# A change to a kernel

A Trainium2 kernel in raw Bass. Each change is traced through the code before it is run; then its result is given, and at the end why.

## The inputs

The reference program's inputs, by name, type and shape:

~~~text
x: float32 [8, 256, 256]
ctx_1024: float32 [8, 120, 256]
mask_BxSxS2_bk1: bool [8, 256, 120]
L0_xattn_Wq: float32 [256, 1024]
L0_xattn_bq: float32 [1024]
L0_xattn_Wk: float32 [256, 1024]
L0_xattn_bk: float32 [1024]
L0_xattn_Wv: float32 [256, 1024]
L0_xattn_bv: float32 [1024]
L0_xattn_Wo: float32 [1024, 256]
L0_xattn_bo: float32 [256]
L0_ffn_Wg: float32 [256, 8]
L0_ffn_W1: float32 [8, 256, 1024]
L0_ffn_b1: float32 [8, 1024]
L0_ffn_W2: float32 [8, 1024, 256]
L0_ffn_b2: float32 [8, 256]
L0_ffn_Ws1: float32 [256, 1024]
L0_ffn_bs1: float32 [1024]
L0_ffn_Ws2: float32 [1024, 256]
L0_ffn_bs2: float32 [256]
~~~

## The kernel

This version passes the check below. Parts that the changes do not touch are left out, as marked.

~~~python
import concourse.bass as bass
from concourse import mybir
from contextlib import ExitStack
F32 = mybir.dt.float32
F32R = mybir.dt.float32r
BF16 = mybir.dt.bfloat16
I32 = mybir.dt.int32
U32 = mybir.dt.uint32
U8 = mybir.dt.uint8
ALU = mybir.AluOpType
ACT = mybir.ActivationFunctionType
AX = mybir.AxisListType
def xattn_moe_kernel(nc, x, ctx_in, mask, wq, bq, wk, bk, wv, bv, wo, bo,
                     wg, w1, b1, w2, b2, ws1, bs1, ws2, bs2, out):
    B, S, C = x.shape
# ... lines 16 to 18 left out
    P = 128
    KC = C // P
    PAIRS = HD // P
    TILES = B * S // P
    GB = 2
    G = B // GB
    GT = TILES // G
    QT = S // P
    GW = GT * P
# ... lines 28 to 31 left out
    NE = wg.shape[1]
    F = w1.shape[2]
    NF = F // P
    TE = TILES * NE
    NBLK = 2 * TILES + NE - 1
# ... lines 37 to 45 stand in the diff
    es = ExitStack()
    with es:
        def sem(name):
            return es.enter_context(nc.semaphore(name))
        def sb(name, shape, dt, stack=es):
# ... lines 51 to 63 stand in the diff
        wq_lo, wq_hi = sb("wq_lo", [P, WCOLS], F32R, w), sb("wq_hi", [P, WCOLS], F32R, w)
        wo_lo, wo_hi = sb("wo_lo", [P, WCOLS], F32R, w), sb("wo_hi", [P, WCOLS], F32R, w)
        w.close()
        wv_raw, _wv = sb("wv_raw", [P, WCOLS], F32), sb("wv_rest", [P, WCOLS], F32)
        wk_raw, _wk = sb("wk_raw", [P, WCOLS], F32), sb("wk_rest", [P, WCOLS], F32)
        wq_raw, w1b1 = sb("wq_raw", [P, WCOLS], F32), sb("w1b1", [P, WCOLS], F32)
        wo_raw, w1b3 = sb("wo_raw", [P, WCOLS], F32), sb("w1b3", [P, WCOLS], F32)
        aT_hi = sb("aT_hi", [P, PAIRS, GW], F32R)
        aT_lo = sb("aT_lo", [P, PAIRS, GW], F32R)
        xT_hi = sb("xT_hi", [P, KC, GW], F32R)
        xT_lo = sb("xT_lo", [P, KC, GW], F32R)
        xg = sb("xg", [P, GT, C], F32)
        bias_t = sb("bias_t", [P, NBIAS], F32)
        brows = sb("brows", [NBIAS, P], F32)
        bo_bc = sb("bo_bc", [P, C], F32)
# ... lines 79 to 85 stand in the diff
        l2 = sb("l2", [2 * NE, GW], F32)
        stats = sb("stats", [P, GT, 6], F32)
        mv = sb("mv", [P, GT, 2], F32)
# ... lines 89 to 102 left out
        ones8 = sb("ones8", [P, NE], F32)
# ... lines 104 to 107 left out
        AHEAD = 8
# ... lines 109 to 111 left out
        w2s = nc.dram_tensor("w2s", (2 * NE * P, NF * C), F32, kind="Internal").ap()
        slots = nc.dram_tensor("slots", (NBLK * P, ROW), F32, kind="Internal").ap()
# ... lines 114 to 123 left out
        qh = sb("qh", [P, 2, GW], F32, a)
# ... lines 125 to 127 left out
        a.close()
        z.close()
        zs = ExitStack()
        zs_front = sb("zs_front", [P, (2 * (G - 1) - 1) * KC * GW], F32, zs)
# ... lines 132 to 144 stand in the diff
        rm = {n: sb("rm_" + n, [P, TILES], F32, am) for n in ("m", "sum", "rs", "m1", "t1", "m2", "t2", "den", "rden", "w1", "w2", "p1", "p2")}
        assign = sb("assign", [P, NE, TILES], BF16, am)
        inc = sb("inc", [P, NE, TILES], F32, am)
        pos = sb("pos", [P, NE, TILES], F32, am)
        falling = sb("falling", [P, NE], F32, am)
# ... lines 150 to 159 stand in the diff
        zm.close()
        ps = ExitStack()
        def pb(name):
            return ps.enter_context(nc.psum_tensor(name, [P, 512], F32))
        bank_q, bank_k, bank_m, bank_o = pb("bank_q"), pb("bank_k"), pb("bank_m"), pb("bank_o")
        bank_s = [pb("bank_s0"), pb("bank_s1")]
# ... lines 166 to 180 stand in the diff
        ctx_v = ctx_in.rearrange("b k c -> k b c")
        out_f = out.rearrange("b s c -> (b s) c")
# ... lines 183 to 185 left out
        PIECES = []
        quarters = lambda t, h: t[:, :].rearrange("p (k n) -> p k n", k=KC)[:, :, h * HALF // 2:(h + 1) * HALF // 2]
        for name, h, part in (("k", 0, 2), ("q", 0, 2), ("v", 0, 1), ("v", 1, 1), ("q", 1, 2), ("k", 1, 2), ("q", 1, 1), ("k", 1, 1)):
            src, homes = {"q": (wq, (wq_raw, wq_lo, wq_hi)), "k": (wk, (wk_raw, wk_lo, wk_hi)), "v": (wv, (wv_raw, wv_lo, wv_hi))}[name]
            width = HALF // part
# ... lines 191 to 197 stand in the diff
        NP = NF * C // CW
        w2_cols = lambda half, c: w2s[(half * NE + c // NP) * P:(half * NE + c // NP + 1) * P, c % NP * CW:(c % NP + 1) * CW]
# ... lines 200 to 202 left out
        b1_all = bias_t[:, 3 * PAIRS + NF:].rearrange("p (e f) -> p e f", e=NE)
        def x_banks(g):
            return bank_q, bank_k if g else bank_o
# ... lines 206 to 209 left out
        def three(o, st, mo, first, last):
            nc.tensor.matmul(o, st(0), mo(0), start=first, stop=False)
            nc.tensor.matmul(o, st(0), mo(1), start=False, stop=False)
            return nc.tensor.matmul(o, st(1), mo(0), start=False, stop=last)
# ... lines 214 to 217 left out
        def wait_normalized(eng, stat):
            for g in range(G):
                if ln1_stat(g) == stat:
                    eng.wait_ge(s["ln1"], GT * (g + 1))
# ... lines 222 to 233 left out
        with nc.Block() as block:
            @block.sync
            def _(sp):
                def load_piece(i):
                    src, raw, _, _ = PIECES[i]
# ... lines 239 to 277 left out
                sp.dma_start(slots.rearrange("(b p) n -> p b n", p=P), padrow[:, :].rearrange("p (a n) -> p a n", a=1)
                             .broadcast_to([P, NBLK, ROW])).then_inc(s["padded"], 16)
                for n in range(N):
# ... lines 281 to 286 left out
                    if n == N - PAIRS:
                        sp.wait_ge(s["vp"], 4 * G)
                        sp.dma_start(cols(wv_raw, F), rows_v(ws1)).then_inc(s["ws1_in"], 16)
                sp.wait_ge(s["qk_k"], N)
# ... lines 291 to 306 stand in the diff
                for part in range(NF // W2_PART):
                    load_expert(0, part)
                sp.wait_ge(s["yp"], G * GT)
                store(3)
                def landed(e, part):
# ... lines 312 to 322 stand in the diff
                sp.wait_ge(s["outst"], 16 * G)
            @block.gpsimd
            def _(pool):
                pool.dma_start(bo_bc[:, :], bo.rearrange("(a n) -> a n", a=1).broadcast_to([P, C])).then_inc(s["bo_in"], 16)
                pool.dma_start(bs2_bc[:, :], bs2.rearrange("(a n) -> a n", a=1).broadcast_to([P, C])).then_inc(s["bs2_in"], 16)
                def rsqrt(stat):
                    pool.wait_ge(s["dv_ag"], stat * GT + GT)
                    nc.gpsimd.tensor_tensor(vareps[:, :], mv[:, :, 1], epst[:, :], ALU.add).then_inc(s["ve"], 1)
# ... lines 331 to 334 left out
                    nc.gpsimd.tensor_tensor(mneg[:, :], mv[:, :, 0], mone[:, :], ALU.mult).then_inc(s["dv_ms"], 1)
                    pool.wait_ge(s["dv_ms"], stat + 1)
                    pool.wait_ge(s["dv_rs"], stat + 1)
                    nc.gpsimd.tensor_tensor(nbias[:, :], mneg[:, :], rstd[:, :], ALU.mult).then_inc(s["dv_nb"], 1)
                def add_row(dst, src, row, done):
                    nc.gpsimd.tensor_tensor(dst, src, row[:, :].rearrange("p (a c) -> p a c", a=1).broadcast_to([P, 2, C]),
                                            ALU.add).then_inc(s[done], 1)
# ... lines 342 to 361 left out
                    nc.gpsimd.tensor_copy(ph[:, c % 2, :], praw[:, c % 2, :]).then_inc(s["p_hi"], 1)
                    pool.wait_ge(s["p_hi"], c + 1)
                    nc.gpsimd.tensor_tensor(pl[:, c % 2, :], praw[:, c % 2, :], ph[:, c % 2, :].bitcast(F32), ALU.subtract).then_inc(s["p_lo"], 1)
# ... lines 365 to 425 left out
                def hidden_lo(n):
                    pool.wait_ge(s["h_hi"], n + 1)
                    nc.gpsimd.tensor_tensor(hT_lo[:, n % NF, :], sh[:, n % 2, :], hT_hi[:, n % NF, :].bitcast(F32),
                                            ALU.subtract).then_inc(s["h_lo_pool"], 1)
# ... lines 430 to 433 left out
                pool.wait_ge(s["placed"], 1)
                pool.wait_ge(s["half"], 2)
                pool.wait_ge(s["padded"], 16)
                for t in range(TILES):
                    for c in range(2):
                        nc.gpsimd.indirect_dma_start(
                            out=slots, out_offset=bass.IndirectOffsetOnAxis(ap=place[:, c, t:t + 1].bitcast(U32), axis=0),
                            in_=xrows[:, t, :], in_offset=None).then_inc(s["scat"], 16)
# ... lines 442 to 457 stand in the diff
                def sums(tile, tiles):
                    for t in tiles:
# ... lines 460 to 467 left out
                def normalize(tile, done, stat, dst, tiles=range(GT)):
                    dve.wait_ge(s["dv_rs"], stat + 1)
                    for t in tiles:
                        nc.vector.tensor_scalar(dst(t), tile(t), mv[:, t, 0:1], rstd[:, t:t + 1],
                                                ALU.subtract, ALU.mult).then_inc(s[done], 1)
                def piece_lo(i):
                    dve.wait_ge(s["w_hi"], i + 1)
                    _, raw, low, high = PIECES[i]
                    nc.vector.tensor_tensor(low, raw, high.bitcast(F32), ALU.subtract).then_inc(s["w_lo"], 1)
                def add_mask(g):
# ... lines 478 to 480 left out
                    nc.vector.tensor_scalar(maskb[:, :, :], masku[:, :, :],
                                            MASKED, None, ALU.mult).then_inc(s["mb"], 1)
# ... lines 483 to 616 left out
                def link(ins):
                    steps[0] += 1
                    ins.then_inc(s["rdve"], 1)
                    dve.wait_ge(s["rdve"], steps[0])
                def over(v, n):
                    return v.rearrange("p (t a) -> p t a", a=1).broadcast_to([P, v.shape[1], n])
# ... lines 623 to 647 left out
                link(nc.vector.tensor_reduce(rm["sum"][:, :], rt["p"][:, :, :], AX.X, ALU.add))
# ... lines 649 to 666 left out
                link(nc.vector.tensor_tensor(rm["w1"][:, :], rm["m1"][:, :], rm["rden"][:, :], ALU.mult))
# ... lines 668 to 671 left out
                def shared_sum(g):
                    for t in range(GT):
# ... lines 674 to 677 left out
                        nc.vector.scalar_tensor_tensor(out=xa, in0=bank_d[t][:, 0:C], scalar=SHARED, in1=xa,
                                                       op0=ALU.mult, op1=ALU.add).then_inc(s["ysum"], 1)
                shared_sum(0)
                dve.wait_ge(s["rpre"], 1)
                pre = bank_m[:, 0:TE].rearrange("p (e t) -> p e t", t=TILES)
                tot = bank_m[:, TE:2 * TE].rearrange("p (e t) -> p e t", t=TILES)
                flat1 = lambda v: v.rearrange("p e t -> p (e t)")
                link(nc.vector.tensor_tensor_scan(flat1(inc[:, :, :]), flat1(reset[:, :, :]), bank_m[:, TE:2 * TE], 0.0, ALU.mult, ALU.add))
# ... lines 686 to 709 stand in the diff
                        if n >= POOL_LO:
# ... lines 711 to 745 stand in the diff
                row = 0
                for v in (bq, bk, bv, bs1):
# ... lines 748 to 752 left out
                def piece_hi(i, part=slice(None)):
                    act.wait_ge(wraw_in[i], 16)
                    nc.scalar.activation(PIECES[i][3][:, part, :], PIECES[i][1][:, part, :], ACT.Copy).then_inc(s["w_hi"], 1)
                def x_turned(g):
                    for k in range(KC):
                        act.wait_ge(s["xt"], g * KC + k + 1)
                        nc.scalar.activation(xT_hi[:, k, :], x_banks(g)[k][:, :], ACT.Copy).then_inc(s["xt_hi"], 1)
                def c_turned(g):
                    act.wait_ge(s["ct"], g + 1)
                    nc.scalar.activation(cT_hi[:, :, :], bank_m[:, 0:KC * GB * SK], ACT.Copy).then_inc(s["ct_hi"], 1)
                def values(g, h):
                    act.wait_ge(s["vp"], 4 * g + 2 * h + 1)
                    nc.scalar.activation(vals[:, 0, h * 512:(h + 1) * 512], (bank_m, bank_t[0])[h][0:SK, :], ACT.Copy).then_inc(s["v_act"], 1)
# ... lines 766 to 779 left out
                def exps(n):
                    for h in range(2):
# ... lines 782 to 784 left out
                        for t in range(GT):
                            st = (slice(None), n % 2, h, slice(t, t + 1))
                            last = nc.scalar.activation(pr[:, n % 2, h, t, :], bank_s[h][:, t * SK:(t + 1) * SK], ACT.Exp,
                                                        bias=nmax[st], accum_out=ssum[st])
# ... lines 789 to 813 left out
                for n in range(N):
# ... lines 815 to 829 left out
                    if n == 0:
# ... lines 831 to 836 left out
                        nc.scalar.activation(wg_hl[:, :, 0:NE], wg_raw[:, :, :], ACT.Copy).then_inc(s["wg_in"], 1)
# ... lines 838 to 852 left out
                    if g + 1 == G and 2 <= p < 6:
                        shared_hi("ws1", wv_raw, wv_hi, p - 2)
                a_hi(N - 2)
# ... lines 856 to 861 stand in the diff
                    if n >= 2:
                        wait_h_lo(act, n - 2)
                    nc.scalar.activation(sh[:, n % 2, :], bank_s[n % 2][:, :], ACT.Silu, bias=bs1c[:, f:f + 1]).then_inc(s["silu"], 1)
                    act.wait_ge(s["silu"], n + 1)
                    if n == 0:
                        act.wait_ge(s["wo_d"], 2 * G)
                    nc.scalar.activation(hT_hi[:, f, :], sh[:, n % 2, :], ACT.Copy).then_inc(s["h_hi"], 1)
# ... lines 869 to 915 stand in the diff
                    pe.wait_ge(s["ln1"], (g + 1) * GT)
                    if g:
# ... lines 918 to 1136 left out
                    nc.tensor.matmul(bank_m[:, TE:2 * TE], onesb[:, :], a_, start=True, stop=True).then_inc(s["rpre"], 1)
# ... lines 1138 to 1154 left out
                for n in range(G * NF):
# ... lines 1156 to 1164 left out
                        logits_turn(G - 1)
                    if n == NF + 1:
                        prefix()
# ... lines 1168 to 1215 stand in the diff
    import numpy as _np
    import concourse.bacc as _bacc
# ... lines 1218 to 1221 left out
    for name in _INS:
        a = _np.ascontiguousarray(inputs[name])
        arrays[f"in_{name}"] = a
        args.append(nc.dram_tensor(f"in_{name}", a.shape, _mybir.dt.from_np(a.dtype), kind="ExternalInput").ap())
# ... lines 1226 to 1230 left out
~~~

## The check

Each version is built for the chip and then run in the instruction-level simulator with its race detector on. The run must end, and the outputs must be finite and agree with the reference within bounds. A version can fail by a data race, a semaphore race, a deadlock, NaN or inf, wrong values, a read of memory that it has not written, or a refusal by the build. The simulator fills memory that was never written with NaN and refuses most reads of bytes that still belong to an earlier tile.

## Change 1, to the kernel above

~~~diff
--- before.py
+++ after.py
@@ -37,9 +37,22 @@
     NOBODY = B * S
     ROW = C + 9
     MASKED = -1e30
-    U = 4
     XU = 16
-    YW = 3
+    YW = 4
+    NW, NN, WR = TILES, NE - 1, 2 * P
+    SEQ = []
+    for w in range(NW):
+        SEQ.append((True, w))
+        if w >= 3 and w % 2:
+            SEQ.append((False, (w - 3) // 2))
+    NS = len(SEQ)
+    assert NS == NW + NN
+    TILE0 = [sum(2 if w else 1 for w, _ in SEQ[:n]) for n in range(NS + 1)]
+    UNIT0 = [sum(4 if w else 2 for w, _ in SEQ[:n]) for n in range(NS + 1)]
+    SLOT_OF = [n for n in range(NS) for _ in range(TILE0[n], TILE0[n + 1])]
+    ROWS = [r for wide, j in SEQ for r in ((2 * j, 2 * j + 1) if wide else (2 * NW + j,))]
+    WIDE_AT = [n for n in range(NS) if SEQ[n][0]]
+    NARROW_AT = [n for n in range(NS) if not SEQ[n][0]]
     WCOLS = KC * HD
     HALF = HD // 2
     NBIAS = 3 * PAIRS + NF + NE * NF
@@ -51,13 +64,15 @@
             return stack.enter_context(nc.sbuf_tensor(name, shape, dt))
         ident = sb("ident", [P, P], F32)
         identb = sb("identb", [P, P], BF16)
-        xall = sb("xall", [P, TILES, C], F32)
+        xl = ExitStack()
+        xall = sb("xall", [P, TILES, C], F32, xl)
+        xl.close()
+        hh_lo = sb("hh_lo", [P, 2, 4, 512], F32R)
         r = ExitStack()
         xrows = sb("xrows", [P, TILES, ROW], F32, r)
         r.close()
-        hh_hi = sb("hh_hi", [P, 2, NF, P], F32R)
-        hh_lo = sb("hh_lo", [P, 2, NF, P], F32R)
-        _xr = sb("xrows_rest", [P, TILES * ROW - 4 * NF * P], F32)
+        hh_hi = sb("hh_hi", [P, 2, 4, 512], F32R)
+        _xr = sb("xrows_rest", [P, TILES * ROW - 2 * 4 * 512], F32)
         w = ExitStack()
         wv_lo, wv_hi = sb("wv_lo", [P, WCOLS], F32R, w), sb("wv_hi", [P, WCOLS], F32R, w)
         wk_lo, wk_hi = sb("wk_lo", [P, WCOLS], F32R, w), sb("wk_hi", [P, WCOLS], F32R, w)
@@ -79,7 +94,7 @@
         bs2_bc = sb("bs2_bc", [P, C], F32)
         padrow = sb("padrow", [P, ROW], F32)
         startsi = sb("startsi", [P, NE], I32)
-        ebi = sb("ebi", [P, 2, NBLK], I32)
+        ebi = sb("ebi", [P, 2, NS], I32)
         lg = sb("lg", [P, TILES, NE], F32)
         wg_raw = sb("wg_raw", [P, KC, NE], F32)
         wg_hl = sb("wg_hl", [P, KC, 2 * NE], F32R)
@@ -132,13 +147,13 @@
         praw = sb("praw", [P, 2, CW], F32, zs)
         zs.close()
         zm = ExitStack()
-        hbT = sb("hbT", [P, 2, NF, P], F32, zm)
+        hbT = sb("hbT", [P, 4, 512], F32, zm)
         b2_bc = sb("b2_bc", [P, NE, C], F32, zm)
-        xsT = sb("xsT", [P, 2, KC, P], F32, zm)
+        xsn = sb("xsn", [P, KC, P], F32, zm)
         yb = sb("yb", [P, 2, C], F32, zm)
         yw = sb("yw", [P, YW, C], F32, zm)
         b1_col = sb("b1_col", [P, 2, NF], F32, zm)
-        zrest = sb("zrest", [P, 2 * (G - 1) * KC * GW - 2 * NF * P - NE * C - 2 * KC * P - (2 + YW) * C - 2 * NF], F32, zm)
+        zrest = sb("zrest", [P, 2 * (G - 1) * KC * GW - 4 * 512 - NE * C - KC * P - (2 + YW) * C - 2 * NF], F32, zm)
         am = ExitStack()
         xs = sb("xs", [P, XU, ROW], F32, am)
         rt = {n: sb("rt_" + n, [P, TILES, NE], F32, am) for n in ("d", "p", "eq", "oh1", "oh2", "p2", "tmp")}
@@ -150,10 +165,11 @@
         blockno = sb("blockno", [P, NBLK], F32, am)
         cnti = sb("cnti", [P, NE], I32, am)
         blocks = sb("blocks", [P, NE], F32, am)
-        ends = sb("ends", [P, NE], F32, am)
-        starts = sb("starts", [P, NE], F32, am)
-        cmpb = sb("cmpb", [P, NBLK, NE - 1], F32, am)
-        ebf = sb("ebf", [P, NBLK], F32, am)
+        rs = {n: sb("rs_" + n, [P, NE], F32, am) for n in ("pairs", "odd", "pairs_in", "odd_in", "fits", "wide", "wide_in", "wide_end", "wide_at",
+                                                           "have", "narrow", "narrow_in", "narrow_at", "rows", "first", "jump")}
+        room = sb("room", [P, 1], F32, am)
+        cmpb = sb("cmpb", [P, NS, NE - 1], F32, am)
+        ebf = sb("ebf", [P, NS], F32, am)
         place = sb("place", [P, 2, TILES], I32, am)
         nop = sb("nop", [P, 1], F32, am)
         am.close()
@@ -166,15 +182,15 @@
         bank_t = [pb("bank_t0"), pb("bank_t1")]
         ps.close()
         bank_d = [bank_q, bank_k, bank_t[0], bank_t[1]]
-        bank_h, bank_x, bank_y = bank_s, bank_o, bank_m
+        bank_u, bank_x, bank_y = bank_s + bank_t, bank_o, [bank_m, bank_q]
         names = """pad padded ve brow_in b_t biased bo_in bq_s xg_front xg_in mask_in ctx_in w_hi w_lo w_lo_pool wg_in wg_s bs2_in bs2_s const zeros iot
                    ln1 xbo xt ct xt_hi xt_lo ct_hi ct_lo vp v_act v_dve mb qk_q qk_k q_s k_s
                    sc mx ex rc nrm tp pt pv a_hi a_lo wo_d x2 ln2 dv_st dv_ag dv_rs dv_ms dv_nb
                    ztp z_hi z_lo lg2 l2_s lgt lgc xb2 ws1_in ws2_in ws1_hi ws1_lo ws2_hi ws2_lo hp silu h_hi h_lo_pool h_lo_dve yp half ysum outst
-                   rexp rdve rpre scat placed ebready b2in we_in0 we_in1 we_ready xsT_p xsT_c g1 b1_c hsilu hh_hi_s hh_lo_s p_in0 p_in1 p_hi p_lo p_hi_out p_lo_out g2 yadd yw_s added nopped""".split()
+                   rexp rdve rpre scat placed ebready b2in we_in0 we_in1 we_ready xsT_p xsT_h xsT_l w1_hi w1_lo w1n_in w2n_in g1 b1_c hsilu hh_hi_s hh_lo_s g2w p_in0 p_in1 p_hi p_lo p_hi_out p_lo_out g2 yadd yw_s added nopped""".split()
         s = {n: sem(n) for n in names}
         wraw_in = [sem(f"wraw_in{i}") for i in range(9)]
-        w1_in = [sem(f"w1_in{i}") for i in range(U)]
+        w1_in = [sem(f"w1_in{i}") for i in range(2)]
         xs_in = [sem(f"xs_in{i}") for i in range(XU)]
         x_v = x.rearrange("b (t p) c -> p (b t) c", p=P)
         m_v = mask.rearrange("b (t p) k -> p (b t) k", p=P)
@@ -191,7 +207,21 @@
             PIECES.append((rows_v(src)[:, :, h * width:(h + 1) * width],) + tuple((halves, quarters)[part - 1](t, h) for t in homes))
         PIECES.append((rows_v(wo),) + tuple(t[:, :].rearrange("p (k n) -> p k n", n=C) for t in (wo_raw, wo_lo, wo_hi)))
         cols = lambda t, n: t[:, :].rearrange("p (k n) -> p k n", n=n)
-        w1_home = [t[:, :].rearrange("p (k f) -> p k f", k=KC) for t in (wq_raw, w1b1, wo_raw, w1b3)]
+        w1_raw, w1_low, w1_high = ([cols(t, F) for t in ts] for ts in ((wq_raw, wo_raw), (wq_lo, wo_lo), (wq_hi, wo_hi)))
+        w1n = cols(wv_raw, F)
+        w2n_hi, w2n_lo = cols(wk_hi, C), cols(wk_lo, C)
+        xsT_hi, xsT_lo = (v[:, :, :].rearrange("p k n -> p (k n)").rearrange("p (r k n) -> p r k n", r=2, k=KC) for v in (xT_hi, xT_lo))
+        def load_w1(eng, w):
+            e = eng.value_load(ebi[0:1, 0, w:w + 1], min_val=0, max_val=NE - 1)
+            eng.dma_start(w1_raw[w % 2], w1[bass.ds(e, 1), :, :].rearrange("a (k p) n -> p (a k) n", p=P)).then_inc(w1_in[w % 2], 16)
+        def load_w1n(eng, j):
+            e = eng.value_load(ebi[0:1, 0, NW + j:NW + j + 1], min_val=0, max_val=NE - 1)
+            eng.dma_start(w1n, w1[bass.ds(e, 1), :, :].rearrange("a (k p) n -> p (a k) n", p=P)).then_inc(s["w1n_in"], 16)
+        def load_w2n(eng, j):
+            e = eng.value_load(ebi[0:1, 0, NW + j:NW + j + 1], min_val=0, max_val=NE - 1)
+            for half, home in enumerate((w2n_hi, w2n_lo)):
+                part = w2s[half * NE * P:(half + 1) * NE * P, :].rearrange("(e p) n -> e p n", p=P)
+                eng.dma_start(home.bitcast(F32), part[bass.ds(e, 1), :, :].rearrange("a p (f c) -> p (a f) c", c=C)).then_inc(s["w2n_in"], 16)
         hT_hi, hT_lo = aT_hi, aT_lo
         w2_hi, w2_lo = (v[:, :, :].rearrange("p a n -> p (a n)").rearrange("p (r f c) -> p r f c", r=2, f=NF) for v in (aT_hi, aT_lo))
         ph, pl = zg_hi[:, G - 2, :, :], zg_lo[:, G - 2, :, :]
@@ -291,16 +321,15 @@
                 sp.dma_start(cols(wk_raw, C), rows_v(ws2)).then_inc(s["ws2_in"], 16)
                 store(0)
                 sp.wait_ge(s["ebready"], 1)
-                for i in range(U):
-                    e = sp.value_load(ebi[0:1, 0, i:i + 1], min_val=0, max_val=NE - 1)
-                    sp.dma_start(w1_home[i], w1[bass.ds(e, 1), :, :].rearrange("a (k p) n -> p (a k) n", p=P)).then_inc(w1_in[i], 16)
+                for w in range(2):
+                    load_w1(sp, w)
                 store(1)
                 sp.wait_ge(s["hp"], 3 * NF)
                 sp.dma_start(b2_bc[:, :, :], b2.rearrange("(a e) c -> a e c", a=1).broadcast_to([P, NE, C])).then_inc(s["b2in"], 16)
                 store(2)
                 sp.wait_ge(s["scat"], 2 * TILES * 16)
-                for i in range(AHEAD):
-                    sp.dma_start(xs[:, i, :], slots[i * P:(i + 1) * P, :]).then_inc(xs_in[i], 16)
+                for q in range(AHEAD):
+                    sp.dma_start(xs[:, q, :], slots[ROWS[q] * P:(ROWS[q] + 1) * P, :]).then_inc(xs_in[q], 16)
                 sp.wait_ge(s["half"], G)
                 sp.wait_ge(s["p_hi_out"], 16 * NPIECES)
                 sp.wait_ge(s["p_lo_out"], 16 * NPIECES)
@@ -312,11 +341,14 @@
                     sp.wait_ge(s[("we_in0", "we_in1")[part % 2]], 32 * (e * STEPS // 2 + part // 2 + 1))
                 for e in range(NE):
                     if e >= 2:
-                        sp.wait_ge(s["g2"], 1 + sp.value_load(startsi[0:1, e - 1:e], min_val=0, max_val=NBLK))
+                        sp.wait_ge(s["g2w"], 1 + sp.value_load(startsi[0:1, e - 1:e], min_val=0, max_val=NW))
                     for part in range(STEPS if e else 0):
                         if part >= 2:
                             landed(e, part - 2)
                         load_expert(e, part)
+                    if e == 1:
+                        load_w1n(sp, 0)
+                        load_w2n(sp, 0)
                     for part in (STEPS - 2, STEPS - 1):
                         landed(e, part)
                     sp.sem_inc(s["we_ready"], 1)
@@ -442,16 +474,17 @@
                 nc.gpsimd.memset(nop[:, :], 0.0).then_inc(s["nopped"], 1)
                 last_token = pool.to_reg(B * S - 1)
                 pool.wait_ge(s["outst"], 16 * G)
-                for i in range(NBLK):
-                    pool.wait_ge(s["yw_s"], i + 1)
-                    if i:
-                        pool.wait_ge(s["added"], 16 * i)
-                    pool.wait_ge(s["nopped"], i + 1)
-                    nc.gpsimd.tensor_tensor(nop[:, :], nop[:, :], nop[:, :], ALU.add).then_inc(s["nopped"], 1)
-                    nc.gpsimd.indirect_dma_start(
-                        out=out_f, out_offset=bass.IndirectOffsetOnAxis(ap=xs[:, i % XU, C:C + 1].bitcast(U32), axis=0),
-                        in_=yw[:, i % YW, :], in_offset=None, bounds_check=last_token, oob_is_err=False,
-                        compute_op=ALU.add).then_inc(s["added"], 16)
+                for n in range(NS):
+                    for q in range(TILE0[n], TILE0[n + 1]):
+                        pool.wait_ge(s["yw_s"], q + 1)
+                        if n:
+                            pool.wait_ge(s["added"], 16 * TILE0[n])
+                        pool.wait_ge(s["nopped"], q + 1)
+                        nc.gpsimd.tensor_tensor(nop[:, :], nop[:, :], nop[:, :], ALU.add).then_inc(s["nopped"], 1)
+                        nc.gpsimd.indirect_dma_start(
+                            out=out_f, out_offset=bass.IndirectOffsetOnAxis(ap=xs[:, q % XU, C:C + 1].bitcast(U32), axis=0),
+                            in_=yw[:, q % YW, :], in_offset=None, bounds_check=last_token, oob_is_err=False,
+                            compute_op=ALU.add).then_inc(s["added"], 16)
                 pool.wait_ge(s["added"], 16 * NBLK)
             @block.vector
             def _(dve):
@@ -686,24 +719,56 @@
                 link(nc.vector.tensor_scalar(cnti[:, :], inc[:, :, TILES - 1], float(P - 1), None, ALU.add))
                 link(nc.vector.tensor_scalar(cnti[:, :], cnti[:, :], 7, None, ALU.arith_shift_right))
                 link(nc.vector.tensor_copy(blocks[:, :], cnti[:, :]))
-                link(nc.vector.tensor_tensor_scan(ends[:, :], ones8[:, :], blocks[:, :], 0.0, ALU.mult, ALU.add))
-                link(nc.vector.tensor_tensor(starts[:, :], ends[:, :], blocks[:, :], ALU.subtract))
+                R = {n: v[:, :] for n, v in rs.items()}
+                def running(out, v):
+                    link(nc.vector.tensor_tensor_scan(out, ones8[:, :], v, 0.0, ALU.mult, ALU.add))
+                link(nc.vector.tensor_scalar(cnti[:, :], cnti[:, :], 1, None, ALU.arith_shift_right))
+                link(nc.vector.tensor_copy(R["pairs"], cnti[:, :]))
+                link(nc.vector.scalar_tensor_tensor(out=R["odd"], in0=R["pairs"], scalar=-2.0, in1=blocks[:, :], op0=ALU.mult, op1=ALU.add))
+                running(R["pairs_in"], R["pairs"])
+                running(R["odd_in"], R["odd"])
+                link(nc.vector.tensor_scalar(room[:, :], rs["pairs_in"][:, NE - 1:NE], -1.0, float(NW), ALU.mult, ALU.add))
+                link(nc.vector.tensor_tensor(R["fits"], room[:, :].broadcast_to([P, NE]), R["odd_in"], ALU.is_ge))
+                link(nc.vector.tensor_tensor(R["fits"], R["fits"], R["odd"], ALU.mult))
+                link(nc.vector.tensor_tensor(R["wide"], R["pairs"], R["fits"], ALU.add))
+                running(R["wide_in"], R["wide"])
+                link(nc.vector.tensor_scalar(R["wide_end"], R["wide_in"], float(NW), None, ALU.min))
+                link(nc.vector.tensor_tensor(R["wide_at"], R["wide_in"], R["wide"], ALU.subtract))
+                link(nc.vector.tensor_scalar(R["wide_at"], R["wide_at"], float(NW), None, ALU.min))
+                link(nc.vector.tensor_tensor(R["have"], R["wide_end"], R["wide_at"], ALU.subtract))
+                link(nc.vector.scalar_tensor_tensor(out=R["narrow"], in0=R["have"], scalar=-2.0, in1=blocks[:, :], op0=ALU.mult, op1=ALU.add))
+                link(nc.vector.tensor_scalar(R["narrow"], R["narrow"], 0.0, None, ALU.max))
+                running(R["narrow_in"], R["narrow"])
+                link(nc.vector.tensor_tensor(R["narrow_at"], R["narrow_in"], R["narrow"], ALU.subtract))
+                link(nc.vector.tensor_scalar(R["rows"], R["have"], float(WR), None, ALU.mult))
+                link(nc.vector.tensor_scalar(R["first"], R["wide_at"], float(WR), None, ALU.mult))
+                link(nc.vector.tensor_scalar(R["jump"], R["narrow_at"], float(P), float(NW * WR), ALU.mult, ALU.add))
+                link(nc.vector.tensor_tensor(R["jump"], R["jump"], R["rows"], ALU.subtract))
+                link(nc.vector.tensor_tensor(R["jump"], R["jump"], R["first"], ALU.subtract))
                 link(nc.vector.tensor_tensor(pos[:, :, :], inc[:, :, :], tot, ALU.subtract))
                 link(nc.vector.tensor_tensor(pos[:, :, :], pos[:, :, :], pre, ALU.add))
-                link(nc.vector.scalar_tensor_tensor(out=pos[:, :, :], in0=over(starts[:, :], TILES), scalar=float(P),
-                                                    in1=pos[:, :, :], op0=ALU.mult, op1=ALU.add))
+                link(nc.vector.tensor_tensor(inc[:, :, :], pos[:, :, :], over(R["rows"], TILES), ALU.is_ge))
+                link(nc.vector.tensor_tensor(inc[:, :, :], inc[:, :, :], over(R["jump"], TILES), ALU.mult))
+                link(nc.vector.tensor_tensor(pos[:, :, :], pos[:, :, :], inc[:, :, :], ALU.add))
+                link(nc.vector.tensor_tensor(pos[:, :, :], pos[:, :, :], over(R["first"], TILES), ALU.add))
                 for c in range(2):
                     link(nc.vector.tensor_tensor(rt["tmp"][:, :, :], rt[("oh1", "oh2")[c]][:, :, :],
                                                  pos[:, :, :].rearrange("p e t -> p t e"), ALU.mult))
                     link(nc.vector.tensor_reduce(rm[("p1", "p2")[c]][:, :], rt["tmp"][:, :, :], AX.X, ALU.add))
                     link(nc.vector.tensor_copy(place[:, c, :], rm[("p1", "p2")[c]][:, :]))
-                nc.vector.tensor_copy(startsi[:, :], starts[:, :]).then_inc(s["placed"], 1)
-                link(nc.vector.tensor_tensor(cmpb[:, :, :], over(blockno[:, :], NE - 1),
-                                             starts[:, 1:NE].rearrange("p (a e) -> p a e", a=1).broadcast_to([P, NBLK, NE - 1]), ALU.is_ge))
+                nc.vector.tensor_copy(startsi[:, :], R["wide_at"]).then_inc(s["placed"], 1)
+                for at, size, part in ((R["wide_at"], NW, slice(0, NW)), (R["narrow_at"], NN, slice(NW, NS))):
+                    link(nc.vector.tensor_tensor(cmpb[:, part, :], over(blockno[:, 0:size], NE - 1),
+                                                 at[:, 1:NE].rearrange("p (a e) -> p a e", a=1).broadcast_to([P, size, NE - 1]), ALU.is_ge))
                 link(nc.vector.tensor_reduce(ebf[:, :], cmpb[:, :, :], AX.X, ALU.add))
                 link(nc.vector.tensor_copy(ebi[:, 0, :], ebf[:, :]))
                 dve.wait_ge(s["placed"], 1)
                 nc.vector.tensor_scalar(ebi[:, 1, :], ebi[:, 0, :], 1, None, ALU.bitwise_and).then_inc(s["ebready"], 1)
+                def w1_lo(w):
+                    for k in range(KC):
+                        dve.wait_ge(s["w1_hi"], KC * w + k + 1)
+                        nc.vector.tensor_tensor(w1_low[w % 2][:, k, :], w1_raw[w % 2][:, k, :], w1_high[w % 2][:, k, :].bitcast(F32),
+                                                ALU.subtract).then_inc(s["w1_lo"], 1)
                 for g in range(G):
                     for f in range(NF):
                         n = g * NF + f
@@ -711,35 +776,62 @@
                             hidden_lo(n)
                         if g > 1 and f == 1:
                             shared_sum(g - 1)
+                        if g == G - 1 and f == NF - 1:
+                            w1_lo(0)
                 shared_sum(G - 1)
-                def bias(i):
-                    e = dve.value_load(ebi[0:1, 0, i:i + 1], min_val=0, max_val=NE - 1)
-                    nc.vector.tensor_copy(b1_col[:, i % 2, :], b1_all[:, bass.ds(e, 1), :].rearrange("p a f -> p (a f)")).then_inc(s["b1_c"], 1)
-                def inner_lo(i):
-                    for h in range(2):
-                        q = slice(h * NF // 2, (h + 1) * NF // 2)
-                        dve.wait_ge(s["hh_hi_s"], 2 * i + h + 1)
-                        nc.vector.tensor_tensor(hh_lo[:, i % 2, q, :], hbT[:, i % 2, q, :], hh_hi[:, i % 2, q, :].bitcast(F32),
+                def expert(eng, n):
+                    wide, j = SEQ[n]
+                    at = j if wide else NW + j
+                    return eng.value_load(ebi[0:1, 0, at:at + 1], min_val=0, max_val=NE - 1)
+                def bias(n):
+                    e = expert(dve, n)
+                    nc.vector.tensor_copy(b1_col[:, n % 2, :], b1_all[:, bass.ds(e, 1), :].rearrange("p a f -> p (a f)")).then_inc(s["b1_c"], 1)
+                def rows_lo(n):
+                    if SEQ[n][0]:
+                        dve.wait_ge(s["xsT_h"], n + 1)
+                        nc.vector.tensor_tensor(xsT_lo[:, n % 2, :, :].rearrange("p k n -> p (k n)"), bank_x[:, :],
+                                                xsT_hi[:, n % 2, :, :].bitcast(F32).rearrange("p k n -> p (k n)"), ALU.subtract).then_inc(s["xsT_l"], 1)
+                def inner_lo(n):
+                    for i in range(UNIT0[n], UNIT0[n + 1]):
+                        dve.wait_ge(s["hh_hi_s"], i + 1)
+                        if i == 0:
+                            dve.wait_ge(s["outst"], 16 * G)
+                        u = i - UNIT0[n]
+                        nc.vector.tensor_tensor(hh_lo[:, n % 2, u, :], hbT[:, i % 4, :], hh_hi[:, n % 2, u, :].bitcast(F32),
                                                 ALU.subtract).then_inc(s["hh_lo_s"], 1)
+                def y_out(n):
+                    e = expert(dve, n)
+                    for q in range(TILE0[n], TILE0[n + 1]):
+                        t = q - TILE0[n]
+                        if t == 0:
+                            dve.wait_ge(s["g2"], n + 1)
+                        else:
+                            dve.wait_ge(s["g2w"], 2 + SEQ[n][1])
+                        nc.vector.tensor_tensor(yb[:, q % 2, :], bank_y[n % 2][:, t * C:(t + 1) * C], b2_bc[:, bass.ds(e, 1), :].rearrange("p a c -> p (a c)"),
+                                                ALU.add).then_inc(s["yadd"], 1)
+                        if q >= YW:
+                            dve.wait_ge(s["added"], 16 * TILE0[SLOT_OF[q - YW] + 1])
+                        dve.wait_ge(s["yadd"], q + 1)
+                        nc.vector.tensor_scalar(yw[:, q % YW, :], yb[:, q % 2, :], xs[:, q % XU, bass.ds(e + (C + 1), 1)], None,
+                                                ALU.mult).then_inc(s["yw_s"], 1)
                 dve.wait_ge(s["ebready"], 1)
                 bias(0)
                 bias(1)
+                rows_lo(0)
+                rows_lo(1)
+                w1_lo(1)
                 inner_lo(0)
                 dve.wait_ge(s["b2in"], 16)
-                for i in range(NBLK):
-                    if i + 1 < NBLK:
-                        inner_lo(i + 1)
-                    if i + 2 < NBLK:
-                        bias(i + 2)
-                    e = dve.value_load(ebi[0:1, 0, i:i + 1], min_val=0, max_val=NE - 1)
-                    dve.wait_ge(s["g2"], i + 2)
-                    nc.vector.tensor_tensor(yb[:, i % 2, :], bank_y[:, 0:C], b2_bc[:, bass.ds(e, 1), :].rearrange("p a c -> p (a c)"),
-                                            ALU.add).then_inc(s["yadd"], 1)
-                    if i >= YW:
-                        dve.wait_ge(s["added"], 16 * (i - YW + 1))
-                    dve.wait_ge(s["yadd"], i + 1)
-                    nc.vector.tensor_scalar(yw[:, i % YW, :], yb[:, i % 2, :], xs[:, i % XU, bass.ds(e + (C + 1), 1)], None,
-                                            ALU.mult).then_inc(s["yw_s"], 1)
+                for n in range(NS):
+                    if n + 1 < NS:
+                        wide, w = SEQ[n + 1]
+                        if wide and w + 1 < NW:
+                            w1_lo(w + 1)
+                        inner_lo(n + 1)
+                    if n + 2 < NS:
+                        rows_lo(n + 2)
+                        bias(n + 2)
+                    y_out(n)
             @block.scalar
             def _(act):
                 act.dma_start(xg[:, 2:, :], x_v[:, 2:GT, :]).then_inc(s["xg_in"], 16)
@@ -856,6 +948,9 @@
                 a_hi(N - 1)
                 for c in range(4):
                     shared_hi("ws2", wk_raw, wk_hi, c)
+                def w1_hi(w, k):
+                    act.wait_ge(w1_in[w % 2], 16 * (w // 2 + 1))
+                    nc.scalar.activation(w1_high[w % 2][:, k, :], w1_raw[w % 2][:, k, :], ACT.Copy).then_inc(s["w1_hi"], 1)
                 for n in range(G * NF):
                     f = n % NF
                     act.wait_ge(s["hp"], n + 1)
@@ -869,47 +964,66 @@
                     if n == 4:
                         for k in range(KC):
                             z_hi(G - 1, k, (bank_q, bank_k)[k])
+                    if n >= G * NF - KC:
+                        w1_hi(0, n - (G * NF - KC))
                     if n == NF - 1:
                         act.wait_ge(s["rdve"], at_exp[0])
                         nc.scalar.activation(rt["p"][:, :, :], rt["d"][:, :, :], ACT.Exp).then_inc(s["rexp"], 1)
                 act.wait_ge(s["ebready"], 1)
-                def load_rows(i):
-                    if i >= XU:
-                        act.wait_ge(s["added"], 16 * (i - XU + 1))
-                    act.dma_start(xs[:, i % XU, :], slots[i * P:(i + 1) * P, :]).then_inc(xs_in[i % XU], 16)
-                def load_w1(i):
-                    if i >= U:
-                        act.wait_ge(s["g1"], 2 * (i - U + 1))
-                    e = act.value_load(ebi[0:1, 0, i:i + 1], min_val=0, max_val=NE - 1)
-                    act.dma_start(w1_home[i % U], w1[bass.ds(e, 1), :, :].rearrange("a (k p) n -> p (a k) n", p=P)).then_inc(w1_in[i % U], 16)
-                def silu(i):
-                    act.wait_ge(s["b1_c"], i + 1)
-                    for h in range(2):
-                        act.wait_ge(s["g1"], 2 * i + h + 1)
-                        for c in range(NF // 2):
-                            f = h * NF // 2 + c
-                            last = nc.scalar.activation(hbT[:, i % 2, f, :], bank_h[h][:, c * P:(c + 1) * P], ACT.Silu,
-                                                        bias=b1_col[:, i % 2, f:f + 1])
+                def load_rows(q):
+                    if q >= XU:
+                        act.wait_ge(s["added"], 16 * TILE0[SLOT_OF[q - XU] + 1])
+                    act.dma_start(xs[:, q % XU, :], slots[ROWS[q] * P:(ROWS[q] + 1) * P, :]).then_inc(xs_in[q % XU], 16)
+                def silu(n):
+                    act.wait_ge(s["b1_c"], n + 1)
+                    width = WR if SEQ[n][0] else P
+                    for i in range(UNIT0[n], UNIT0[n + 1]):
+                        u = i - UNIT0[n]
+                        act.wait_ge(s["g1"], i + 1)
+                        if i >= 4:
+                            act.wait_ge(s["hh_lo_s"], i - 3)
+                        for c in range(512 // width):
+                            f = 512 // width * u + c
+                            q = slice(c * width, (c + 1) * width)
+                            last = nc.scalar.activation(hbT[:, i % 4, q], bank_u[u][:, q], ACT.Silu, bias=b1_col[:, n % 2, f:f + 1])
                         last.then_inc(s["hsilu"], 1)
-                        act.wait_ge(s["hsilu"], 2 * i + h + 1)
-                        q = slice(h * NF // 2, (h + 1) * NF // 2)
-                        nc.scalar.activation(hh_hi[:, i % 2, q, :], hbT[:, i % 2, q, :], ACT.Copy).then_inc(s["hh_hi_s"], 1)
-                def rows_t(i):
-                    act.wait_ge(s["xsT_p"], i + 1)
-                    nc.scalar.activation(xsT[:, i % 2, :, :], bank_x[:, 0:KC * P], ACT.Copy).then_inc(s["xsT_c"], 1)
+                        act.wait_ge(s["hsilu"], i + 1)
+                        nc.scalar.activation(hh_hi[:, n % 2, u, :], hbT[:, i % 4, :], ACT.Copy).then_inc(s["hh_hi_s"], 1)
+                def rows_t(n):
+                    act.wait_ge(s["xsT_p"], n + 1)
+                    if SEQ[n][0]:
+                        nc.scalar.activation(xsT_hi[:, n % 2, :, :].rearrange("p k n -> p (k n)"), bank_x[:, :], ACT.Copy).then_inc(s["xsT_h"], 1)
+                    else:
+                        nc.scalar.activation(xsn[:, :, :], bank_x[:, :].rearrange("p (k n) -> p k n", k=KC)[:, :, 0:P],
+                                             ACT.Copy).then_inc(s["xsT_h"], 1)
+                def next_loads(n):
+                    wide, j = SEQ[n]
+                    act.wait_ge(s["g1"], UNIT0[n + 1])
+                    if wide and j + 2 < NW:
+                        load_w1(act, j + 2)
+                    if not wide and j + 1 < NN:
+                        load_w1n(act, j + 1)
                 rows_t(0)
                 rows_t(1)
+                for k in range(KC):
+                    w1_hi(1, k)
                 silu(0)
-                load_w1(U)
-                for i in range(NBLK):
-                    if i + 1 < NBLK:
-                        silu(i + 1)
-                    if i + 2 < NBLK:
-                        rows_t(i + 2)
-                    if i + U + 1 < NBLK:
-                        load_w1(i + U + 1)
-                    if i + AHEAD < NBLK:
-                        load_rows(i + AHEAD)
+                next_loads(0)
+                for n in range(NS):
+                    if n + 1 < NS:
+                        wide, w = SEQ[n + 1]
+                        if wide and w + 1 < NW:
+                            for k in range(KC):
+                                w1_hi(w + 1, k)
+                        silu(n + 1)
+                        next_loads(n + 1)
+                    if n + 2 < NS:
+                        rows_t(n + 2)
+                    if n and not SEQ[n - 1][0] and SEQ[n - 1][1] + 1 < NN:
+                        act.wait_ge(s["g2"], n)
+                        load_w2n(act, SEQ[n - 1][1] + 1)
+                    for q in range(TILE0[n] + AHEAD, min(TILE0[n + 1] + AHEAD, NBLK)):
+                        load_rows(q)
             @block.tensor
             def _(pe):
                 def turn_rows(g):
@@ -1168,48 +1282,77 @@
                     if n % NF == NF - 1:
                         down(n // NF)
                 pe.wait_ge(s["ebready"], 1)
-                def rows_t(i):
-                    pe.wait_ge(xs_in[i % XU], 16 * (i // XU + 1))
-                    if i:
-                        pe.wait_ge(s["xsT_c"], i)
-                    for k in range(KC):
-                        last = nc.tensor.transpose(bank_x[:, k * P:(k + 1) * P], xs[:, i % XU, k * P:(k + 1) * P], ident[:, :])
+                def rows_t(n):
+                    if n:
+                        pe.wait_ge(s["xsT_h"], n)
+                        pe.wait_ge(s["xsT_l"], sum(wide for wide, _ in SEQ[:n]))
+                    for q in range(TILE0[n], TILE0[n + 1]):
+                        t = q - TILE0[n]
+                        pe.wait_ge(xs_in[q % XU], 16 * (q // XU + 1))
+                        for k in range(KC):
+                            last = nc.tensor.transpose(bank_x[:, k * WR + t * P:k * WR + (t + 1) * P], xs[:, q % XU, k * P:(k + 1) * P], ident[:, :])
                     last.then_inc(s["xsT_p"], 1)
-                def expert_up(i):
-                    pe.wait_ge(w1_in[i % U], 16 * (i // U + 1))
-                    pe.wait_ge(s["xsT_c"], i + 1)
-                    for h in range(2):
-                        if i:
-                            pe.wait_ge(s["hsilu"], 2 * i)
-                        else:
-                            pe.wait_ge(s["silu"], G * NF)
-                        for c in range(NF // 2):
-                            f = h * NF // 2 + c
+                def wait_unit(n, u):
+                    users = [m for m in range(n) if u < UNIT0[m + 1] - UNIT0[m]]
+                    if users:
+                        pe.wait_ge(s["hsilu"], UNIT0[users[-1]] + u + 1)
+                    elif u < 2:
+                        pe.wait_ge(s["silu"], G * NF)
+                    else:
+                        pe.wait_ge(s["ysum"], G * GT)
+                def expert_up(n):
+                    wide, j = SEQ[n]
+                    if wide:
+                        pe.wait_ge(s["w1_lo"], KC * (j + 1))
+                        pe.wait_ge(s["xsT_l"], j + 1)
+                    else:
+                        pe.wait_ge(s["w1n_in"], 16 * (j + 1))
+                        pe.wait_ge(s["xsT_h"], n + 1)
+                    for u in range(UNIT0[n + 1] - UNIT0[n]):
+                        wait_unit(n, u)
+                        for c in range(2 if wide else 4):
                             for k in range(KC):
-                                last = nc.tensor.matmul(bank_h[h][:, c * P:(c + 1) * P], w1_home[i % U][:, k, f * P:(f + 1) * P],
-                                                        xsT[:, i % 2, k, :], start=k == 0, stop=k == KC - 1)
+                                if wide:
+                                    f = 2 * u + c
+                                    last = three(bank_u[u][:, c * WR:(c + 1) * WR], lambda lo: (w1_low if lo else w1_high)[j % 2][:, k, f * P:(f + 1) * P],
+                                                 lambda lo: (xsT_lo if lo else xsT_hi)[:, n % 2, k, :], k == 0, k == KC - 1)
+                                else:
+                                    f = 4 * u + c
+                                    last = nc.tensor.matmul(bank_u[u][:, c * P:(c + 1) * P], w1n[:, k, f * P:(f + 1) * P],
+                                                            xsn[:, k, :], start=k == 0, stop=k == KC - 1)
                         last.then_inc(s["g1"], 1)
-                def expert_down(i):
-                    e = pe.value_load(ebi[0:1, 0, i:i + 1], min_val=0, max_val=NE - 1)
-                    slot = pe.value_load(ebi[0:1, 1, i:i + 1], min_val=0, max_val=1)
-                    pe.wait_ge(s["hh_lo_s"], 2 * (i + 1))
-                    pe.wait_ge(s["we_ready"], e + 1)
-                    if i:
-                        pe.wait_ge(s["yadd"], i)
-                    for f in range(NF):
-                        last = three(bank_y[:, 0:C], lambda lo: (hh_lo if lo else hh_hi)[:, i % 2, f, :],
-                                     lambda lo: (w2_lo if lo else w2_hi)[:, bass.ds(slot, 1), f, :].rearrange("p a c -> p (a c)"), f == 0, f == NF - 1)
-                    last.then_inc(s["g2"], 1)
-                pe.sem_inc(s["g2"], 1)
+                def expert_down(n):
+                    wide, j = SEQ[n]
+                    pe.wait_ge(s["hh_lo_s"], UNIT0[n + 1])
+                    if n >= 2:
+                        pe.wait_ge(s["yadd"], TILE0[n - 1])
+                    if wide:
+                        e = pe.value_load(ebi[0:1, 0, j:j + 1], min_val=0, max_val=NE - 1)
+                        slot = pe.value_load(ebi[0:1, 1, j:j + 1], min_val=0, max_val=1)
+                        pe.wait_ge(s["we_ready"], e + 1)
+                        for t in range(2):
+                            for f in range(NF):
+                                h = slice(f % 2 * WR + t * P, f % 2 * WR + (t + 1) * P)
+                                last = three(bank_y[n % 2][:, t * C:(t + 1) * C], lambda lo: (hh_lo if lo else hh_hi)[:, n % 2, f // 2, h],
+                                             lambda lo: (w2_lo if lo else w2_hi)[:, bass.ds(slot, 1), f, :].rearrange("p a c -> p (a c)"), f == 0, f == NF - 1)
+                            last.then_inc(s[("g2", "g2w")[t]], 1)
+                    else:
+                        pe.wait_ge(s["w2n_in"], 32 * (j + 1))
+                        for f in range(NF):
+                            h = slice(f % 4 * P, (f % 4 + 1) * P)
+                            last = three(bank_y[n % 2][:, 0:C], lambda lo: (hh_lo if lo else hh_hi)[:, n % 2, f // 4, h],
+                                         lambda lo: (w2n_lo if lo else w2n_hi)[:, f, :], f == 0, f == NF - 1)
+                        last.then_inc(s["g2"], 1)
+                pe.sem_inc(s["g2w"], 1)
                 rows_t(0)
                 rows_t(1)
                 expert_up(0)
-                for i in range(NBLK):
-                    if i + 1 < NBLK:
-                        expert_up(i + 1)
-                    if i + 2 < NBLK:
-                        rows_t(i + 2)
-                    expert_down(i)
+                for n in range(NS):
+                    if n + 1 < NS:
+                        expert_up(n + 1)
+                    if n + 2 < NS:
+                        rows_t(n + 2)
+                    expert_down(n)
 _INS = ['x', 'ctx_1024', 'mask_BxSxS2_bk1'] + ['L0_xattn_' + n for n in ('Wq', 'bq', 'Wk', 'bk', 'Wv', 'bv', 'Wo', 'bo')] \
     + ['L0_ffn_' + n for n in ('Wg', 'W1', 'b1', 'W2', 'b2', 'Ws1', 'bs1', 'Ws2', 'bs2')]
 def kernel(**inputs):
~~~

### Trace

1. Hunks in order.
- Constants: `U` goes, `YW = 4`; new `SEQ`, `TILE0`, `UNIT0`, `SLOT_OF`, `ROWS`.
- SBUF: `hh_lo` [P,2,4,512] F32R is laid over `xall`; `hh_hi` over `xrows`; `ebi` sized `NS`; `hbT`, `xsn`, `zrest`, `rs`, `room` resized or new.
- PSUM: `bank_u = bank_s + bank_t`, `bank_y = [bank_m, bank_q]`; new semaphores; two `w1_in`.
- Views: `w1_raw/low/high` on wq/wo, `w1n` on `wv_raw`, `w2n_*` on `wk_hi/lo`, `xsT_hi/lo` on `xT_*`; three loaders.
- SP: two w1 loads, rows by `ROWS`, wait on `g2w`, narrow loads at `e == 1`.
- Pool: scatter-adds, waiting once per slot on `added`.
- DVE: routing, `w1_lo`, `rows_lo`, `inner_lo`, `y_out`.
- ACT: `w1_hi`, `silu`, `rows_t`, `next_loads`, `load_w2n`.
- PE: `rows_t`, `wait_unit`, `expert_up`, `expert_down`.

2. Sizes. The shapes fit C=256, KC=2, NF=8, NE=8, GW=512, G=4, TILES=16, NBLK=39. `SEQ` is W0 W1 W2 W3 N0 W4 W5 N1 … W15 N6: 16+7=23, so the assert holds. `TILE0` = 0,2,4,6,8,9,11,13,14,…,39. `hh_lo` is 4096 words, as is `xall` (16×256). `xrows_rest` = 4240−4096 = 144. `zrest` = 6144−2048−2048−256−1536−16 = 240, positive. No new operand pairs two PSUM inputs or puts PSUM on Pool.

3. Routing. Total blocks are at most 39. `wide_at` and `wide_end` are clamped to 16; leftover blocks become narrow, at most 39−32 = 7 when the wide slots fill. Positions are `first + pos`, plus `jump` past `rows`, which lands at `NW*WR + narrow_at*P`. That matches `ROWS` (`2*NW + j`). The arithmetic is consistent.

4. Does `hh_lo` overwrite `xall` early? `inner_lo` at `i == 0` has `dve.wait_ge(s["outst"], 16 * G)`. As far as the printed lines show, `store(3)` needs only `yp`; its body is left out. Closed by that wait, with no cycle visible.

5. `bank_x`, ACT against DVE. `rows_lo` reads it after `xsT_h >= n + 1`; PE rewrites after `xsT_h >= n` and `xsT_l >=` wides before n. For n=5 that is 4, all of W0..W3. Ordered. `xsT_hi[n % 2]` is rewritten at ACT after `silu(n+1)`, which waited `g1` past `expert_up(n)`.

6. `bank_u`. `wait_unit(5, 2)`: the last user is slot 3, `hsilu >= 12+2+1 = 15`, correct. `hbT[i % 4]` waits `hh_lo_s >= i - 3`. `hh_hi[n % 2]` rewrite: `silu(n+2)` waits `g1` from `expert_up(n+2)`, which follows `expert_down(n)` on PE; matmuls complete in program order, per the Trainium skill, PSUM — Partial Sum Buffer.

7. `bank_y` within one wide slot. PE writes t=0 into `bank_y[n % 2][:, 0:256]`, increments `g2`, then runs 24 matmuls for t=1 into columns 256:512 of the same bank before `g2w`. DVE has `if t == 0: dve.wait_ge(s["g2"], n + 1)` and then reads `bank_y[n % 2][:, 0:C]`. For n=0, `g2` reaches 1 after the t=0 group alone. The DVE instructions ahead of it are `w1_lo(2)`, `inner_lo(1)`, `rows_lo(2)` and `bias(2)`. They tie to `expert_up(1)` and `rows_t(2)`, both earlier than `expert_down(0)` on PE. No wait places this read after the t=1 group, and PE has no wait before t=1. All 128 partitions are shared. The Trainium skill, PSUM — Partial Sum Buffer, states that two engines on one bank and quadrant collide even at disjoint columns. This is an unordered bank conflict, in every wide slot, first at n=0.

8. `added` with two scatters in flight. Pool waits `added >= 16 * TILE0[n]` and then issues both tiles of the slot on one semaphore. All waiters use slot boundaries (`16 * TILE0[SLOT_OF[..] + 1]`), and slot n+1 is issued only after slot n completes. So 32, 64, 96, 128, 144 are reachable in one way only. The two scatters of a slot hit `out_f` at distinct tokens of one expert; padding rows are presumably dropped by `bounds_check`, and `padrow`'s fill is left out. `yw[q % 4]` reuse at q=8 waits slot 2's end, `16*6`; no cycle.

9. w1 ring. `load_w1(j + 2)` follows `g1 >= UNIT0[n+1]`, after `expert_up`, which waited `w1_lo >= KC*(j+1)`; the raw reads are finished. `w1_hi(w+1)` overwrites `w1_high[(w+1) % 2]`, last read by `expert_up` of w−1, which ACT observed through `g1`. Cycle check at n=0: ACT `w1_hi(2)` needs load 2, issued in `next_loads(0)`; DVE `w1_lo(2)` precedes `inner_lo(1)`; `silu(1)` needs `hh_lo_s >= 1..4` from `inner_lo(0)`, already done. At n=3 the next slot is narrow and no split runs; W4 was split at n=2. No deadlock here.

10. Narrow weights. `load_w1n(sp, 0)` follows `yp >= G*GT`, so the shared-expert use of `wv_raw`/`wk_*` is over. `load_w2n` for j+1 waits `g2 >= n`: at n=5 that is slot 4's increment (one `g2` per slot), correct. PE waits for both halves, `32*(j+1)`. `xsn` rewrite for N1 (`rows_t(7)`) follows `silu(6)`, past `expert_up(4)`. The F32 DMA into an F32R home through `bitcast` resembles `load_expert`, whose body is left out.

11. `g2w`. It starts at 1 and gains one per wide slot; SP waits `1 + wide_at[e-1]`, meaning all wide slots of experts below e−1 are done. `y_out` waits `2 + j`. Consistent. `we_ready` for expert 1 follows the narrow loads' issue only.

12. First use of `bank_q` as `bank_y[1]`: `expert_down(1)` has no `yadd` wait, but `wait_unit(0, 2)` waited `ysum >= G*GT`, covering `shared_sum`'s reads of `bank_d`. Later reuse waits `yadd >= TILE0[n-1]`, all tiles of slot n−2.

13. Weighing. Semaphore counts, rings and routing close. The open item is step 7: the DVE read of tile 0 in `bank_m` is unordered against PE's tile 1 matmuls in the same bank, on every schedule, and it recurs for sixteen slots. The second wait on `g2w` covers only t=1. Lesser risks lie in the left-out bodies of steps 4 and 10. The forecast is a data race, a PSUM bank conflict at `y_out(0)`.

Verdict before the run: it fails with a data race (chance of passing: 17 in 100).

### Result

The version failed with a data race.

~~~text
PsumBankConflict: PSUM bank conflict (core 0): DVE READ(bank_m) and the earlier PE WRITE(bank_m) both use PSUM bank 2, partitions 0-31, and nothing orders them: the earlier instruction is PE instruction #2445 and engine DVE is only synchronized with PE instructions through #2421.
Prior Instruction I-8946 :  PE Matmult out=[dt.float32@bank_m_set+256:[[512, 128], [1, 256]]] in=[dt.float32r@aT_hi_set:R[PE_tmp_8916][[4096, 128], [1, 256]], dt.float32r@hh_lo_set+1920:[[4096, 128], [1, 128]]] start_tensor_calc=False stop_tensor_calc=True tile_size=(128, 128) tile_position=(0, 0)  update:S[g2w]++1
Current Instruction I-2441 : DVE TensorTensor out=[dt.float32@yb_set:[[512, 128], [1, 256]]] in=[dt.float32@bank_m_set:[[512, 128], [1, 256]], dt.float32@b2_bc_set:R[DVE_tmp_2446][[2048, 128], [1, 256]]] op=AluOpType.add  update:S[yadd]++1
~~~

## Trying a fix

Step 7 found it: the read is `y_out(0)`'s tile 0 in `bank_m`; the write, at +256, is tile 1's last matmul. #2445 is 24 past #2421, exactly that second group. Every wide slot needs `g2w` before either tile's read.

~~~diff
--- before.py
+++ after.py
@@ -804,5 +804,5 @@
                     for q in range(TILE0[n], TILE0[n + 1]):
                         t = q - TILE0[n]
-                        if t == 0:
+                        if not SEQ[n][0]:
                             dve.wait_ge(s["g2"], n + 1)
                         else:
~~~

Both reads of wide slot j now wait for `g2w >= 2 + j`, one initial count plus j + 1 completed slots; narrow slots keep `g2`. The t=1 group has no wait on `y_out(n)`, so no cycle arises, and slot n+1 uses the other bank. No storage changes. A later fault may have been hidden, chiefly the two accumulating scatters in flight per wide slot; their tokens should be distinct, so passing is favoured. Chance of passing: 77 in 100.

The patched version passed the check.

The run confirms that `g2w` orders both reads of a wide slot after tile 1's matmuls in the simulator; the patched version was not run on a chip. This cures the fault and gives up only the overlap of those matmuls with tile 0's read and the work that depends on that read. "Every wide slot needs `g2w`" is too strong: giving the two tiles separate banks, with reuse guarded, would also separate the accesses.

## Why change 1 failed

The rule comes from the Trainium skill, PSUM — Partial Sum Buffer: two engines may not touch one bank and quadrant at once, even at disjoint columns. By that page a chip raises `PSUM_COLLISION` and the read can return wrong data (not run).

The kernel before the change held one tile in its bank, and `pe.wait_ge(s["yadd"], i)` kept each later group behind the read of the tile before it.

The trace in hindsight. Step 7 decided it, with the right cause.

Step 1 says that Pool waits once per slot on `added`; the wait stands in the tile loop and runs before each tile of every slot after slot 0, with one count per slot.

Step 9 leaves out that `w1_raw` and `w1_low` share bytes, since `wq_raw` and `wo_raw` are laid where `wq_lo` and `wo_lo` stood. Finished raw reads alone would not free the ring for the next load; the wait on `g1`, which the step also names, covers the matmuls' reads of the low part.

Some steps rested on left-out lines or a guess: step 2 (shapes inferred; the message's rows of 4096, 2048 and 512 agree), step 4 ("`store(3)` needs only `yp`"), step 8 (`padrow`'s fill) and step 10 (the end of shared-expert use, the body of `load_expert`). The patched version leaves those lines unchanged, which settles these doubts for the simulator check only. The forecast's doubt about two scatters in flight was not borne out by the check.

To carry over. When a change packs two matmul outputs into one quadrant of one PSUM bank and signals each separately, check that the reader of the first is ordered against PE's writes of the second. Disjoint columns on the same partitions do not separate them.
